# A change to a kernel

A Trainium2 kernel in raw Bass. Each change is traced through the code before it is run; then its result is given, and at the end why.

## The inputs

From the reference program:

~~~python
kernel_name = 'mk_macaron_d1_jaxref_r8_6b26a0'
_drawn_inputs = setup_inputs
def setup_inputs(seed: int=0):
    np.random.seed(seed)
    _w = jnp.asarray
    def _L0_attn_setup():
        import jax, jax.numpy as jnp
        import numpy as np
        HEADS = 8
        BLOCK = 32
        key = jax.random.key(seed)
        ks = jax.random.split(key, 4)
        b, n, d, f = (4, 512, 128, 128)
        x = jax.random.normal(ks[0], (b, n, d), dtype=jnp.float32)
        w_qkv = jax.random.normal(ks[1], (3 * d, d), dtype=jnp.float32) * d ** (-0.5)
        w_out = jax.random.normal(ks[2], (d, d), dtype=jnp.float32) * d ** (-0.5)
        b_out = jnp.zeros((d,), dtype=jnp.float32)
        proj = jax.random.normal(ks[3], (HEADS, d // HEADS, f), dtype=jnp.float32) * (d // HEADS) ** (-0.5)
        return {'x': x, 'w_qkv': w_qkv, 'w_out': w_out, 'b_out': b_out, 'proj': proj}
    _L0_attn_in = _L0_attn_setup()
    def _L0_ffn_setup():
        import jax, jax.numpy as jnp
        import numpy as np
        HIDDEN = 128
        INTER = 512
        key = jax.random.key(seed)
        k1, k2, k3, k4, k5 = jax.random.split(key, 5)
        hidden_states = jax.random.normal(k1, (4, 256, HIDDEN), dtype=jnp.float32)
        W1 = jax.random.normal(k2, (HIDDEN, INTER), dtype=jnp.float32) * (1.0 / np.sqrt(HIDDEN))
        b1 = jax.random.normal(k3, (INTER,), dtype=jnp.float32) * 0.02
        W2 = jax.random.normal(k4, (INTER, HIDDEN), dtype=jnp.float32) * (1.0 / np.sqrt(INTER))
        b2 = jax.random.normal(k5, (HIDDEN,), dtype=jnp.float32) * 0.02
        return {'hidden_states': hidden_states, 'W1': W1, 'b1': b1, 'W2': W2, 'b2': b2}
    _L0_ffn_in = _L0_ffn_setup()
    _d = {'L0_attn_x': _L0_attn_in['x'], 'L0_attn_w_qkv': _L0_attn_in['w_qkv'], 'L0_attn_w_out': _L0_attn_in['w_out'], 'L0_attn_b_out': _L0_attn_in['b_out'], 'L0_attn_proj': _L0_attn_in['proj'], 'L0_ffn_W1': _L0_ffn_in['W1'], 'L0_ffn_b1': _L0_ffn_in['b1'], 'L0_ffn_W2': _L0_ffn_in['W2'], 'L0_ffn_b2': _L0_ffn_in['b2']}
    _x0 = _d['L0_attn_x']
    _d['L0_attn_x'] = jax.random.normal(jax.random.fold_in(jax.random.key(seed), 1), (4, 512, 128), dtype=_x0.dtype)
    del _x0
    return _d
def setup_inputs(seed=0):
    import zlib
    import numpy as np
    out = dict(_drawn_inputs(seed))
    spreads = {'L0_attn_b_out': (0.0, 0.1)}
    factors = {'L0_attn_proj': 4.806, 'L0_ffn_b1': 5.173, 'L0_ffn_b2': 3.11}
    for name, (base, spread) in spreads.items():
        noise = np.random.default_rng([zlib.crc32(name.encode()), seed]).standard_normal(out[name].shape)
        drawn = base * np.exp(spread * noise) if base else spread * noise
        out[name] = jnp.asarray(drawn.astype(out[name].dtype))
    for name, factor in factors.items():
        out[name] = (out[name] * factor).astype(out[name].dtype)
    return out
~~~

## The kernel

This version passes the check below.

~~~python
from contextlib import ExitStack
import concourse.bass as bass
from concourse import mybir
F32 = mybir.dt.float32
F32R = mybir.dt.float32r
ALU = mybir.AluOpType
ACT = mybir.ActivationFunctionType
P = 128
D = 128
INTER = 512
NI = INTER // P
HEADS = 8
HD = D // HEADS
F = 128
BLOCK = 32
CHUNK = 512
NT = CHUNK // P
NB = P // BLOCK
VW = HD + 1
ROWS = 4 * HD
GROUP = 2
NG = HEADS // GROUP
FEAT_BUFS = 3
EPS = 1e-5
Z_EPS = 1e-8
def macaron_kernel(nc, x, w_qkv, w_out, b_out, proj, W1, b1, W2, b2, out):
    B, N, _ = x.shape
    NC = B * N // CHUNK
    x_chunks = x.rearrange("b n d -> (b n) d").rearrange("(c t p) d -> c p t d", p=P, t=NT)
    out_chunks = out.rearrange("b n d -> (b n) d").rearrange("(c t p) d -> c p t d", p=P, t=NT)
    with ExitStack() as ctx:
        def sb(name, shape, dt=F32):
            return ctx.enter_context(nc.sbuf_tensor(name, shape, dt))
        def sem(name):
            return ctx.enter_context(nc.semaphore(name))
        w1 = sb("w1", [P, INTER])
        w1_hi = sb("w1_hi", [P, INTER], F32R)
        w1_lo = sb("w1_lo", [P, INTER], F32R)
        w2 = sb("w2", [P, NI, D])
        wqkv_rows = sb("wqkv_rows", [P, 3, D])
        wqk_hi = sb("wqk_hi", [P, 2, D], F32R)
        wqk_lo = sb("wqk_lo", [P, 2, D], F32R)
        wv_hi = sb("wv_hi", [P, D], F32R)
        wv_lo = sb("wv_lo", [P, D], F32R)
        wout_rows = sb("wout_rows", [P, D])
        woutT = sb("woutT", [P, D])
        proj_rows = sb("proj_rows", [ROWS, HEADS, F])
        proj_round = sb("proj_round", [ROWS, HEADS, F], F32R)
        proj_packed = sb("proj_packed", [ROWS + 1, HEADS, F], F32R)
        bias_rows = sb("bias_rows", [NI + 1, D])
        bias_cols = sb("bias_cols", [P, NI + 1])
        bout_bc = sb("bout_bc", [P, D])
        ident = sb("ident", [P, P])
        minus_half = sb("minus_half", [P, NT])
        minus_one = sb("minus_one", [P, 1])
        x_in = sb("x_in", [P, NT, D])
        x1 = sb("x1", [P, NT, D])
        x1_bout = sb("x1_bout", [P, NT, D])
        x2 = sb("x2", [P, NT, D])
        x3 = sb("x3", [P, NT, D])
        stats = [sb(f"stats{k}", [P, NT, 6]) for k in range(3)]
        gap = [sb(f"gap{k}", [P, NT]) for k in range(3)]
        gap_sq = [sb(f"gap_sq{k}", [P, NT]) for k in range(3)]
        both = [sb(f"both{k}", [P, NT, 2]) for k in range(3)]
        spread = [sb(f"spread{k}", [P, NT]) for k in range(3)]
        mean = [sb(f"mean{k}", [P, NT]) for k in range(3)]
        var_eps = [sb(f"var_eps{k}", [P, NT]) for k in range(3)]
        rstd = [sb(f"rstd{k}", [P, NT]) for k in range(3)]
        xn = [sb(f"xn{k}", [P, NT, D]) for k in range(3)]
        xnT_hi = [sb(f"xnT_hi{k}", [P, CHUNK], F32R) for k in range(3)]
        xnT_lo = [sb(f"xnT_lo{k}", [P, CHUNK], F32R) for k in range(3)]
        hidden = [sb(f"hidden{k}", [P, NI, CHUNK]) for k in range(2)]
        yT = [sb(f"yT{k}", [P, CHUNK]) for k in range(2)]
        qk_hi = sb("qk_hi", [P, 2, CHUNK], F32R)
        qk_lo = sb("qk_lo", [P, 2, CHUNK], F32R)
        qk_packed = sb("qk_packed", [ROWS + 1, 2, HEADS, CHUNK], F32R)
        expo = sb("expo", [P, 2, 2, CHUNK])
        feat = sb("feat", [P, FEAT_BUFS, 2, CHUNK])
        scores_sb = sb("scores_sb", [P, 2, GROUP, NT, BLOCK])
        v_blocks = sb("v_blocks", [P, NT, HEADS, NB, VW])
        z = sb("z", [P, 2, HEADS // 2, NB])
        z_inv = sb("z_inv", [P, 2, HEADS // 2, NB])
        attn = sb("attn", [P, NB, HEADS, HD])
        attnT = sb("attnT", [P, NT, NB, BLOCK])
        wide = [ctx.enter_context(nc.psum_tensor(f"wide{i}", [P, 2, CHUNK], F32)) for i in range(2)]
        S = [ctx.enter_context(nc.psum_tensor(f"S{i}", [P, CHUNK], F32))[:, :] for i in range(2)]
        O = ctx.enter_context(nc.psum_tensor("O", [P, 2, CHUNK], F32))
        w_loaded = [sem(f"w_loaded{i}") for i in range(7)]
        x_loaded = sem("x_loaded")
        qk_moved = sem("qk_moved")
        stored = sem("stored")
        pool_set = sem("pool_set")
        w_act = sem("w_act")
        consts = sem("consts")
        w_turned = sem("w_turned")
        w_split = sem("w_split")
        turned = [sem(f"turned{k}") for k in range(3)]
        hidden_sum = [sem(f"hidden_sum{k}") for k in range(2)]
        y_sum = [sem(f"y_sum{k}") for k in range(2)]
        y_turned = [sem(f"y_turned{k}") for k in range(2)]
        qk_sum = sem("qk_sum")
        v_sum = sem("v_sum")
        t_sum = sem("t_sum")
        scored = sem("scored")
        mixed = sem("mixed")
        attn_turned = sem("attn_turned")
        out_sum = sem("out_sum")
        exp_done = sem("exp_done")
        scores_out = sem("scores_out")
        xn_hi = [sem(f"xn_hi{k}") for k in range(3)]
        hidden_ready = [sem(f"hidden_ready{k}") for k in range(2)]
        y_ready = [sem(f"y_ready{k}") for k in range(2)]
        qk_hi_ready = sem("qk_hi_ready")
        v_ready = sem("v_ready")
        attnT_ready = sem("attnT_ready")
        stat_part = [sem(f"stat_part{k}") for k in range(3)]
        xn_ready = [sem(f"xn_ready{k}") for k in range(3)]
        xn_lo = [sem(f"xn_lo{k}") for k in range(3)]
        feat_ready = sem("feat_ready")
        z_part = sem("z_part")
        attn_ready = sem("attn_ready")
        x1_ready = sem("x1_ready")
        x2_ready = sem("x2_ready")
        x3_ready = sem("x3_ready")
        qk_lo_ready = sem("qk_lo_ready")
        rstd_ready = [sem(f"rstd_ready{k}") for k in range(3)]
        x1_bout_ready = sem("x1_bout_ready")
        W_W1, W_QKV, W_BIAS, W_W2, W_PROJ, W_OUT, W_BOUT = range(7)
        def wait(eng, semaphore, count):
            if not isinstance(count, int) or count > 0:
                eng.wait_ge(semaphore, count)
        block = ctx.enter_context(nc.Block())
        def schedule(eng, step):
            step(0, True, None)
            with eng.Fori(1, NC - 1) as c:
                step(c, True, True)
            step(NC - 1, None, True)
        @block.sync
        def _(sp):
            def load_x(c):
                wait(sp, x1_ready, c)
                sp.dma_start(x_in[:, :, :], x_chunks[c]).then_inc(x_loaded, 16)
            def move_qk(c):
                wait(sp, qk_hi_ready, c + 1)
                for s in range(2):
                    for r in (0, 2 * HD):
                        sp.dma_start(qk_packed[r:r + HD, s, :, :].bitcast(F32),
                                     qk_hi[:, s, :].bitcast(F32)).then_inc(qk_moved, 16)
                wait(sp, qk_lo_ready, c + 1)
                for s in range(2):
                    for r in (HD, 3 * HD):
                        sp.dma_start(qk_packed[r:r + HD, s, :, :].bitcast(F32),
                                     qk_lo[:, s, :].bitcast(F32)).then_inc(qk_moved, 16)
            def store(c):
                wait(sp, x3_ready, c + 1)
                sp.dma_start(out_chunks[c], x3[:, :, :]).then_inc(stored, 16)
            def step(c, ffn_a, ffn_b):
                if ffn_a is not None:
                    load_x(c + 1)
                    move_qk(c + 1)
                if ffn_b is not None:
                    store(c - 1)
            load_x(0)
            sp.dma_start(w1[:, :], W1).then_inc(w_loaded[W_W1], 16)
            sp.dma_start(wqkv_rows[:, :, :], w_qkv.rearrange("(s r) d -> r s d", s=3)).then_inc(w_loaded[W_QKV], 16)
            sp.dma_start(w2[:, :, :], W2.rearrange("(i p) d -> p i d", p=P)).then_inc(w_loaded[W_W2], 16)
            move_qk(0)
            schedule(sp, step)
            store(NC - 1)
            sp.wait_ge(stored, 16 * NC)
        @block.tensor
        def _(pe):
            def turn_normed(k, c, bank):
                for t in range(NT):
                    wait(pe, xn_ready[k], NT * c + t + 1)
                    mm = pe.transpose(bank[:, t * P:(t + 1) * P], xn[k][:, t, :], ident[:, :])
                mm.then_inc(turned[k], 1)
            def split_product(bank, w_hi, w_lo, k, tokens=slice(0, CHUNK)):
                pe.matmul(bank, w_hi, xnT_hi[k][:, tokens], start=True, stop=False)
                pe.matmul(bank, w_lo, xnT_hi[k][:, tokens], start=False, stop=False)
                return pe.matmul(bank, w_hi, xnT_lo[k][:, tokens], start=False, stop=True)
            def ffn_up(k, half, pair):
                for i in range(2):
                    cols = slice((2 * half + i) * P, (2 * half + i + 1) * P)
                    split_product(pair[:, i, :], w1_hi[:, cols], w1_lo[:, cols], 2 * k).then_inc(hidden_sum[k], 1)
            def ffn_down(k, c, bank):
                for i in range(NI):
                    wait(pe, hidden_ready[k], NI * c + i + 1)
                    mm = pe.matmul(bank, w2[:, i, :], hidden[k][:, i, :], start=(i == 0), stop=(i == NI - 1))
                mm.then_inc(y_sum[k], 1)
            def turn_y(k, c, bank):
                wait(pe, y_ready[k], c + 1)
                for t in range(NT):
                    mm = pe.transpose(bank[:, t * P:(t + 1) * P], yT[k][:, t * P:(t + 1) * P], ident[:, :])
                mm.then_inc(y_turned[k], 1)
            def qk_product(c):
                wait(pe, xn_hi[1], c + 1)
                wait(pe, xn_lo[1], c + 1)
                for s in range(2):
                    mm = split_product(wide[0][:, s, :], wqk_hi[:, s, :], wqk_lo[:, s, :], 1)
                mm.then_inc(qk_sum, 1)
            def v_product(c):
                for t in range(NT):
                    bank, tokens = wide[1][:, 0, t * D:(t + 1) * D], slice(t * P, (t + 1) * P)
                    pe.matmul(bank, xnT_hi[1][:, tokens], wv_hi[:, :], start=True, stop=False)
                    pe.matmul(bank, xnT_hi[1][:, tokens], wv_lo[:, :], start=False, stop=False)
                    mm = pe.matmul(bank, xnT_lo[1][:, tokens], wv_hi[:, :], start=False, stop=True)
                mm.then_inc(v_sum, 1)
            def feature_product(c, h):
                for s in range(2):
                    mm = pe.matmul(wide[h % 2][:, s, :], proj_packed[:, h, :], qk_packed[:, s, h, :],
                                   start=True, stop=True)
                mm.then_inc(t_sum, 1)
            def score(c, h):
                g = h // GROUP
                wait(pe, feat_ready, HEADS * c + h + 1)
                for t in range(NT):
                    for j in range(NB):
                        tok = slice(t * P + j * BLOCK, t * P + (j + 1) * BLOCK)
                        col = ((h % GROUP) * NT + t) * BLOCK
                        mm = pe.matmul(S[g % 2][j * BLOCK:(j + 1) * BLOCK, col:col + BLOCK],
                                       feat[:, h % FEAT_BUFS, 1, tok], feat[:, h % FEAT_BUFS, 0, tok],
                                       start=True, stop=True)
                mm.then_inc(scored, 1)
            def mix(c, g):
                wait(pe, scores_out, NG * c + g + 1)
                for hh in range(GROUP):
                    h = g * GROUP + hh
                    col = (h % (HEADS // 2)) * NB * VW
                    for t in range(NT):
                        mm = pe.matmul(O[t * BLOCK:(t + 1) * BLOCK, h // (HEADS // 2), col:col + NB * VW],
                                       scores_sb[:, g % 2, hh, t, :],
                                       v_blocks[:, t, h, :, :].rearrange("p j w -> p (j w)"),
                                       start=True, stop=True)
                mm.then_inc(mixed, 1)
            def turn_attn(c, bank):
                wait(pe, attn_ready, 2 * c + 2)
                for j in range(NB):
                    mm = pe.transpose(bank[:, j * P:(j + 1) * P],
                                      attn[:, j, :, :].rearrange("p h d -> p (h d)"), ident[:, :])
                mm.then_inc(attn_turned, 1)
            def out_product(c, bank):
                wait(pe, attnT_ready, c + 1)
                for t in range(NT):
                    mm = pe.matmul(bank[:, t * D:(t + 1) * D],
                                   attnT[:, t, :, :].rearrange("p j q -> p (j q)"), woutT[:, :],
                                   start=True, stop=True)
                mm.then_inc(out_sum, 1)
            def step(c, ffn_a, ffn_b):
                O0, O1 = O[:, 0, :], O[:, 1, :]
                wait(pe, qk_moved, 8 * 16 * (c + 1))
                wait(pe, qk_lo_ready, c + 1)
                feature_product(c, 0)
                wait(pe, v_ready, NB * (c + 1))
                feature_product(c, 1)
                wait(pe, x3_ready, c - 1)
                score(c, 0)
                wait(pe, feat_ready, HEADS * c + 1)
                feature_product(c, 2)
                score(c, 1)
                if ffn_b is not None:
                    wait(pe, y_ready[1], c - 1)
                    turn_normed(2, c - 1, O1)
                wait(pe, feat_ready, HEADS * c + 2)
                feature_product(c, 3)
                wait(pe, attnT_ready, c)
                score(c, 2)
                if ffn_a is not None:
                    wait(pe, xn_lo[2], c)
                    turn_normed(0, c + 1, O1)
                wait(pe, feat_ready, HEADS * c + 3)
                feature_product(c, 4)
                score(c, 3)
                if ffn_a is not None:
                    wait(pe, xn_lo[0], c + 2)
                    wait(pe, feat_ready, HEADS * c + 4)
                    ffn_up(0, 0, wide[1])
                wait(pe, x2_ready, c)
                mix(c, 0)
                if ffn_a is not None:
                    wait(pe, feat_ready, HEADS * c + 5)
                    ffn_up(0, 1, wide[0])
                    wait(pe, hidden_ready[0], NI * (c + 1) + 2)
                else:
                    wait(pe, feat_ready, HEADS * c + 4)
                feature_product(c, 5)
                wait(pe, scores_out, NG * c + 1)
                score(c, 4)
                if ffn_a is not None:
                    wait(pe, hidden_ready[0], NI * (c + 1) + 4)
                else:
                    wait(pe, feat_ready, HEADS * c + 5)
                feature_product(c, 6)
                score(c, 5)
                if ffn_a is not None:
                    ffn_down(0, c + 1, O1)
                mix(c, 1)
                wait(pe, feat_ready, HEADS * c + 6)
                feature_product(c, 7)
                wait(pe, scores_out, NG * c + 2)
                score(c, 6)
                if ffn_a is not None:
                    turn_y(0, c + 1, O1)
                score(c, 7)
                if ffn_a is not None:
                    wait(pe, x1_ready, c + 2)
                else:
                    wait(pe, xn_lo[2], c)
                mix(c, 2)
                if ffn_b is not None:
                    wait(pe, xn_lo[2], c)
                    wait(pe, feat_ready, HEADS * c + 7)
                    ffn_up(1, 0, wide[0])
                    wait(pe, feat_ready, HEADS * c + 8)
                    ffn_up(1, 1, wide[1])
                mix(c, 3)
                if ffn_a is not None:
                    wait(pe, scores_out, NG * c + 3)
                    turn_normed(1, c + 1, S[0])
                    if ffn_b is not None:
                        wait(pe, hidden_ready[1], NI * (c - 1) + 2)
                    else:
                        wait(pe, feat_ready, HEADS * c + 7)
                    qk_product(c + 1)
                wait(pe, scores_out, NG * c + 4)
                turn_attn(c, S[1])
                if ffn_b is not None:
                    ffn_down(1, c - 1, O1)
                out_product(c, O0)
                if ffn_a is not None:
                    if ffn_b is not None:
                        wait(pe, hidden_ready[1], NI * c)
                    else:
                        wait(pe, feat_ready, HEADS * c + 8)
                    v_product(c + 1)
                if ffn_b is not None:
                    wait(pe, xn_lo[1], c + 2 if ffn_a is not None else c + 1)
                    wait(pe, scores_out, NG * c + 3)
                    turn_y(1, c - 1, S[0])
            pe.wait_ge(consts, 1)
            turn_normed(0, 0, O[:, 1, :])
            pe.wait_ge(w_loaded[W_BIAS], 32)
            pe.transpose(S[0][:, 0:NI + 1], bias_rows[:, :], ident[0:NI + 1, 0:NI + 1]).then_inc(w_turned, 1)
            pe.wait_ge(w_loaded[W_QKV], 16)
            for s in range(3):
                pe.transpose(wide[1][:, 0, s * D:(s + 1) * D], wqkv_rows[:, s, :], ident[:, :])
            pe.wait_ge(w_loaded[W_OUT], 16)
            pe.transpose(wide[1][:, 0, 3 * D:4 * D], wout_rows[:, :], ident[:, :]).then_inc(w_turned, 1)
            pe.wait_ge(w_split, 2)
            pe.wait_ge(xn_lo[0], 1)
            ffn_up(0, 0, wide[0])
            pe.wait_ge(w_split, 9)
            ffn_up(0, 1, wide[1])
            pe.wait_ge(w_loaded[W_W2], 16)
            ffn_down(0, 0, O[:, 1, :])
            turn_y(0, 0, O[:, 0, :])
            turn_normed(1, 0, S[0])
            qk_product(0)
            v_product(0)
            pe.wait_ge(w_split, 14)
            pe.wait_ge(consts, 6)
            schedule(pe, step)
            pe.wait_ge(y_ready[1], NC - 1)
            turn_normed(2, NC - 1, O[:, 1, :])
            pe.wait_ge(xn_lo[2], NC)
            ffn_up(1, 0, wide[0])
            ffn_up(1, 1, wide[1])
            pe.wait_ge(x2_ready, NC)
            ffn_down(1, NC - 1, O[:, 0, :])
            turn_y(1, NC - 1, O[:, 1, :])
        @block.scalar
        def _(act):
            def normed_hi(k, c, bank):
                wait(act, turned[k], c + 1)
                if k == 1:
                    wait(act, v_sum, c)
                else:
                    wait(act, hidden_sum[k // 2], NI * c)
                nc.scalar.copy(xnT_hi[k][:, :], bank).then_inc(xn_hi[k], 1)
            def relu(k, c, i, bank):
                wait(act, hidden_sum[k], NI * c + i + 1)
                wait(act, y_sum[k], c)
                nc.scalar.activation(hidden[k][:, i, :], bank, ACT.Relu,
                                     bias=bias_cols[:, i:i + 1]).then_inc(hidden_ready[k], 1)
            def y_out(k, c, bank):
                wait(act, y_sum[k], c + 1)
                wait(act, y_turned[k], c)
                nc.scalar.activation(yT[k][:, :], bank, ACT.Identity, bias=bias_cols[:, NI:NI + 1],
                                     scale=0.5).then_inc(y_ready[k], 1)
            def exp(c, h):
                wait(act, t_sum, HEADS * c + h + 1)
                wait(act, feat_ready, HEADS * c + h - 1)
                nc.scalar.activation(expo[:, h % 2, :, :], wide[h % 2][:, :, :], ACT.Exp,
                                     bias=minus_one[:, 0:1]).then_inc(exp_done, 1)
            def scores_copy(c, g):
                wait(act, scored, HEADS * c + GROUP * (g + 1))
                wait(act, mixed, NG * c + g - 1)
                nc.scalar.copy(scores_sb[:, g % 2, :, :, :].rearrange("p h t q -> p (h t q)"),
                               S[g % 2][:, 0:GROUP * NT * BLOCK]).then_inc(scores_out, 1)
            def qk_copy(c):
                wait(act, qk_sum, c + 1)
                wait(act, qk_moved, 8 * 16 * c)
                nc.scalar.copy(qk_hi[:, :, :], wide[0][:, :, :]).then_inc(qk_hi_ready, 1)
            def v_copy(c):
                wait(act, v_sum, c + 1)
                wait(act, mixed, NG * c)
                for j in range(NB):
                    rows = slice(j * BLOCK, (j + 1) * BLOCK)
                    nc.scalar.copy(v_blocks[rows, :, :, j, 0:HD].rearrange("p t h d -> p (t h) d"),
                                   wide[1][rows, 0, :].rearrange("p (th d) -> p th d", d=HD)).then_inc(v_ready, 1)
            def step(c, ffn_a, ffn_b):
                exp(c, 0)
                exp(c, 1)
                exp(c, 2)
                scores_copy(c, 0)
                if ffn_b is not None:
                    normed_hi(2, c - 1, O[:, 1, :])
                exp(c, 3)
                if ffn_a is not None:
                    normed_hi(0, c + 1, O[:, 1, :])
                exp(c, 4)
                scores_copy(c, 1)
                if ffn_a is not None:
                    relu(0, c + 1, 0, wide[1][:, 0, :])
                    relu(0, c + 1, 1, wide[1][:, 1, :])
                    relu(0, c + 1, 2, wide[0][:, 0, :])
                    relu(0, c + 1, 3, wide[0][:, 1, :])
                exp(c, 5)
                exp(c, 6)
                scores_copy(c, 2)
                if ffn_a is not None:
                    y_out(0, c + 1, O[:, 1, :])
                exp(c, 7)
                scores_copy(c, 3)
                if ffn_b is not None:
                    relu(1, c - 1, 0, wide[0][:, 0, :])
                    relu(1, c - 1, 1, wide[0][:, 1, :])
                    relu(1, c - 1, 2, wide[1][:, 0, :])
                    relu(1, c - 1, 3, wide[1][:, 1, :])
                if ffn_a is not None:
                    normed_hi(1, c + 1, S[0][:, :])
                    qk_copy(c + 1)
                wait(act, attn_turned, c + 1)
                wait(act, out_sum, c)
                nc.scalar.copy(attnT[:, :, :, :].rearrange("p t j q -> p j t q"),
                               S[1][:, :].rearrange("p (j t q) -> p j t q", j=NB, t=NT)).then_inc(attnT_ready, 1)
                if ffn_b is not None:
                    y_out(1, c - 1, O[:, 1, :])
                if ffn_a is not None:
                    v_copy(c + 1)
            act.dma_start(bias_rows[0:NI, :], b1.rearrange("(i p) -> i p", p=P)).then_inc(w_loaded[W_BIAS], 16)
            act.dma_start(bias_rows[NI:NI + 1, :], b2.rearrange("(a d) -> a d", a=1)).then_inc(w_loaded[W_BIAS], 16)
            act.dma_start(wout_rows[:, :], w_out).then_inc(w_loaded[W_OUT], 16)
            for r in range(0, ROWS, HD):
                act.dma_start(proj_rows[r:r + HD, :, :], proj.rearrange("h d f -> d h f")).then_inc(w_loaded[W_PROJ], 16)
            act.dma_start(bout_bc[:, :], b_out.rearrange("(a d) -> a d", a=1).broadcast_to([P, D])).then_inc(w_loaded[W_BOUT], 16)
            normed_hi(0, 0, O[:, 1, :])
            act.wait_ge(w_turned, 1)
            nc.scalar.copy(bias_cols[:, 0:NI], S[0][:, 0:NI])
            nc.scalar.mul(bias_cols[:, NI:NI + 1], S[0][:, NI:NI + 1], 0.5).then_inc(w_act, 1)
            act.wait_ge(w_act, 1)
            for i in range(NI):
                relu(0, 0, i, wide[i // 2][:, i % 2, :])
            y_out(0, 0, O[:, 1, :])
            normed_hi(1, 0, S[0][:, :])
            qk_copy(0)
            act.wait_ge(consts, 6)
            v_copy(0)
            schedule(act, step)
            normed_hi(2, NC - 1, O[:, 1, :])
            for i in range(NI):
                relu(1, NC - 1, i, wide[i // 2][:, i % 2, :])
            y_out(1, NC - 1, O[:, 0, :])
        @block.vector
        def _(dve):
            def norm_stats(k, c, src):
                base = 4 * c
                for t in range(NT):
                    bn = nc.vector.bn_stats(stats[k][:, t, :], src[:, t, :])
                bn.then_inc(stat_part[k], 1)
                even, odd = stats[k][:, :, 0:3], stats[k][:, :, 3:6]
                wait(dve, stat_part[k], base + 1)
                nc.vector.tensor_tensor(gap[k][:, :], even[:, :, 1], odd[:, :, 1], ALU.subtract)
                nc.vector.tensor_tensor(both[k][:, :, :], even[:, :, 1:3], odd[:, :, 1:3], ALU.add).then_inc(stat_part[k], 1)
                wait(dve, stat_part[k], base + 2)
                nc.vector.tensor_tensor(gap_sq[k][:, :], gap[k][:, :], gap[k][:, :], ALU.mult)
                nc.vector.tensor_scalar(mean[k][:, :], both[k][:, :, 0], 0.5, None, ALU.mult)
                nc.vector.tensor_scalar(spread[k][:, :], both[k][:, :, 1], 1.0 / D, EPS, ALU.mult, ALU.add).then_inc(stat_part[k], 1)
                wait(dve, stat_part[k], base + 3)
                nc.vector.scalar_tensor_tensor(out=var_eps[k][:, :], in0=gap_sq[k][:, :], scalar=0.25,
                                               in1=spread[k][:, :], op0=ALU.mult, op1=ALU.add).then_inc(stat_part[k], 1)
            def norm_apply(k, c, src):
                wait(dve, rstd_ready[k], c + 1)
                wait(dve, turned[k], c)
                for t in range(NT):
                    nc.vector.tensor_scalar(xn[k][:, t, :], src[:, t, :], mean[k][:, t:t + 1],
                                            rstd[k][:, t:t + 1], ALU.subtract, ALU.mult).then_inc(xn_ready[k], 1)
            def normed_lo(k, c, bank):
                wait(dve, xn_hi[k], c + 1)
                nc.vector.tensor_tensor(xnT_lo[k][:, :], bank, xnT_hi[k][:, :].bitcast(F32),
                                        ALU.subtract).then_inc(xn_lo[k], 1)
            def feature(c, h):
                wait(dve, exp_done, HEADS * c + h + 1)
                wait(dve, scored, HEADS * c + h + 1 - FEAT_BUFS if h >= FEAT_BUFS else HEADS * c)
                nc.vector.scalar_tensor_tensor(
                    out=feat[:, h % FEAT_BUFS, :, :], in0=expo[:, h % 2, :, :], scalar=1.0,
                    in1=wide[h % 2][:, :, :], op0=ALU.min, op1=ALU.max).then_inc(feat_ready, 1)
            def divide(c, half):
                n = HEADS // 2
                sums = O[:, half, 0:n * NB * VW].rearrange("p (h j w) -> p h j w", h=n, j=NB)
                wait(dve, mixed, NG * c + 2 * (half + 1))
                nc.vector.tensor_scalar(z[:, half, :, :], sums[:, :, :, HD], Z_EPS, None,
                                        ALU.add).then_inc(z_part, 1)
                wait(dve, z_part, 4 * c + 2 * half + 1)
                nc.vector.reciprocal(z_inv[:, half, :, :], z[:, half, :, :]).then_inc(z_part, 1)
                wait(dve, z_part, 4 * c + 2 * half + 2)
                wait(dve, attn_turned, c)
                nc.vector.tensor_tensor(
                    attn[:, :, n * half:n * (half + 1), :].rearrange("p j h d -> p h j d"),
                    sums[:, :, :, 0:HD],
                    z_inv[:, half, :, :].rearrange("p h (j a) -> p h j a", a=1).broadcast_to([P, n, NB, HD]),
                    ALU.mult).then_inc(attn_ready, 1)
            def step(c, ffn_a, ffn_b):
                O0, O1 = O[:, 0, :], O[:, 1, :]
                feature(c, 0)
                if ffn_b is not None:
                    norm_apply(2, c - 1, x2)
                feature(c, 1)
                if ffn_a is not None:
                    wait(dve, x_loaded, 16 * (c + 2))
                    norm_stats(0, c + 1, x_in)
                feature(c, 2)
                if ffn_a is not None:
                    norm_apply(0, c + 1, x_in)
                if ffn_b is not None:
                    normed_lo(2, c - 1, O1)
                feature(c, 3)
                if ffn_a is not None:
                    normed_lo(0, c + 1, O1)
                feature(c, 4)
                feature(c, 5)
                feature(c, 6)
                divide(c, 0)
                feature(c, 7)
                if ffn_a is not None:
                    wait(dve, y_turned[0], c + 2)
                    wait(dve, x1_bout_ready, c + 1)
                    add_residual(x1, x_in, O1, x1_ready)
                    wait(dve, x1_ready, c + 2)
                    norm_stats(1, c + 1, x1)
                    norm_apply(1, c + 1, x1)
                divide(c, 1)
                if ffn_a is not None:
                    normed_lo(1, c + 1, S[0][:, :])
                    qk_lo_part(c + 1)
                wait(dve, out_sum, c + 1)
                wait(dve, x1_bout_ready, c + 1)
                if ffn_b is not None:
                    wait(dve, y_turned[1], c)
                    wait(dve, stored, 16 * (c - 1))
                    add_residual(x3, x2, S[0], x3_ready)
                wait(dve, x3_ready, c)
                add_residual(x2, x1_bout, O0, x2_ready)
                wait(dve, x2_ready, c + 1)
                norm_stats(2, c, x2)
            def add_residual(dst, src, bank, ready):
                nc.vector.tensor_tensor(dst[:, :, :].rearrange("p t d -> p (t d)"),
                                        src[:, :, :].rearrange("p t d -> p (t d)"), bank,
                                        ALU.add).then_inc(ready, 1)
            def qk_lo_part(c):
                wait(dve, qk_hi_ready, c + 1)
                wait(dve, qk_moved, 8 * 16 * c)
                nc.vector.tensor_tensor(qk_lo[:, :, :], wide[0][:, :, :], qk_hi[:, :, :].bitcast(F32),
                                        ALU.subtract).then_inc(qk_lo_ready, 1)
            dve.wait_ge(x_loaded, 16)
            norm_stats(0, 0, x_in)
            dve.wait_ge(w_loaded[W_W1], 16)
            nc.vector.tensor_copy(w1_hi[:, :], w1[:, :]).then_inc(w_split, 1)
            dve.wait_ge(w_split, 1)
            nc.vector.tensor_tensor(w1_lo[:, :], w1[:, :], w1_hi[:, :].bitcast(F32), ALU.subtract).then_inc(w_split, 1)
            norm_apply(0, 0, x_in)
            normed_lo(0, 0, O[:, 1, :])
            dve.wait_ge(w_turned, 2)
            turned_w = wide[1][:, 0, :].rearrange("p (s c) -> p s c", c=D)
            for s in range(2):
                nc.vector.tensor_copy(wqk_hi[:, s, :].rearrange("p (d h) -> p d h", h=HEADS),
                                      turned_w[:, s, :].rearrange("p (h d) -> p d h", h=HEADS)).then_inc(w_split, 1)
            nc.vector.tensor_copy(wv_hi[:, :], turned_w[:, 2, :]).then_inc(w_split, 1)
            dve.wait_ge(w_split, 5)
            for s in range(2):
                nc.vector.tensor_tensor(wqk_lo[:, s, :].rearrange("p (d h) -> p d h", h=HEADS),
                                        turned_w[:, s, :].rearrange("p (h d) -> p d h", h=HEADS),
                                        wqk_hi[:, s, :].rearrange("p (d h) -> p d h", h=HEADS).bitcast(F32),
                                        ALU.subtract).then_inc(w_split, 1)
            nc.vector.tensor_tensor(wv_lo[:, :], turned_w[:, 2, :], wv_hi[:, :].bitcast(F32),
                                    ALU.subtract).then_inc(w_split, 1)
            nc.vector.tensor_copy(woutT[:, :], turned_w[:, 3, :]).then_inc(w_split, 1)
            dve.wait_ge(w_loaded[W_PROJ], 16 * 4)
            nc.vector.tensor_copy(proj_round[:, :, :], proj_rows[:, :, :]).then_inc(w_split, 1)
            nc.vector.tensor_copy(proj_packed[0:2 * HD, :, :], proj_rows[0:2 * HD, :, :]).then_inc(w_split, 1)
            dve.wait_ge(w_split, 10)
            nc.vector.tensor_tensor(proj_packed[2 * HD:ROWS, :, :], proj_rows[2 * HD:ROWS, :, :],
                                    proj_round[2 * HD:ROWS, :, :].bitcast(F32), ALU.subtract).then_inc(w_split, 1)
            nc.vector.memset(proj_packed[ROWS:ROWS + 1, :, :].bitcast(F32), 1.0).then_inc(w_split, 1)
            nc.vector.memset(qk_packed[ROWS:ROWS + 1, :, :, :].bitcast(F32), 1.0).then_inc(w_split, 1)
            dve.wait_ge(y_turned[0], 1)
            add_residual(x1, x_in, O[:, 0, :], x1_ready)
            dve.wait_ge(x1_ready, 1)
            norm_stats(1, 0, x1)
            norm_apply(1, 0, x1)
            normed_lo(1, 0, S[0][:, :])
            qk_lo_part(0)
            schedule(dve, step)
            norm_apply(2, NC - 1, x2)
            normed_lo(2, NC - 1, O[:, 1, :])
            dve.wait_ge(y_turned[1], NC)
            dve.wait_ge(stored, 16 * (NC - 1))
            add_residual(x3, x2, O[:, 1, :], x3_ready)
        @block.gpsimd
        def _(pool):
            def reciprocal_root(k, c):
                wait(pool, stat_part[k], 4 * (c + 1))
                wait(pool, xn_ready[k], NT * c)
                nc.gpsimd.tensor_tensor(rstd[k][:, :], var_eps[k][:, :], minus_half[:, :], ALU.pow).then_inc(rstd_ready[k], 1)
            def add_bout(c):
                wait(pool, x1_ready, c + 1)
                wait(pool, x2_ready, c)
                nc.gpsimd.tensor_tensor(x1_bout[:, :, :], x1[:, :, :],
                                        bout_bc[:, :].rearrange("p (a d) -> p a d", a=1).broadcast_to([P, NT, D]),
                                        ALU.add).then_inc(x1_bout_ready, 1)
            def step(c, ffn_a, ffn_b):
                if ffn_a is not None:
                    reciprocal_root(0, c + 1)
                    reciprocal_root(1, c + 1)
                    add_bout(c + 1)
                reciprocal_root(2, c)
            nc.gpsimd.memset(minus_half[:, :], -0.5).then_inc(pool_set, 1)
            nc.gpsimd.memset(ident[:, :], 0.0).then_inc(pool_set, 1)
            pool.wait_ge(pool_set, 2)
            nc.gpsimd.affine_select(out=ident[:, :], in_=ident[:, :], compare_op=ALU.not_equal, fill=1.0,
                                    base=0, pattern=[[-1, P]], channel_multiplier=1).then_inc(consts, 1)
            reciprocal_root(0, 0)
            nc.gpsimd.memset(minus_one[:, :], -1.0)
            nc.gpsimd.memset(v_blocks[:, :, :, :, :], 0.0).then_inc(consts, 1)
            pool.wait_ge(consts, 2)
            for j in range(NB):
                nc.gpsimd.memset(v_blocks[j * BLOCK:(j + 1) * BLOCK, :, :, j, HD:VW], 1.0).then_inc(consts, 1)
                pool.wait_ge(consts, 3 + j)
            pool.wait_ge(w_loaded[W_BOUT], 16)
            reciprocal_root(1, 0)
            add_bout(0)
            schedule(pool, step)
_INS = ['L0_attn_x', 'L0_attn_w_qkv', 'L0_attn_w_out', 'L0_attn_b_out', 'L0_attn_proj',
        'L0_ffn_W1', 'L0_ffn_b1', 'L0_ffn_W2', 'L0_ffn_b2']
def kernel(**inputs):
    import numpy as _np
    import concourse.bacc as _bacc
    from concourse import mybir as _mybir
    from concourse.bass_utils import run_bass_kernel_spmd as _run
    nc = _bacc.Bacc("TRN2", target_bir_lowering=False, num_devices=1)
    arrays, args = {}, []
    for name in _INS:
        a = _np.ascontiguousarray(inputs[name])
        arrays[f"in_{name}_dram"] = a
        args.append(nc.dram_tensor(f"in_{name}_dram", a.shape, _mybir.dt.from_np(a.dtype), kind="ExternalInput").ap())
    shape = inputs['L0_attn_x'].shape
    args.append(nc.dram_tensor("out_0_dram", shape, _mybir.dt.from_np(_np.dtype("float32")), kind="ExternalOutput").ap())
    macaron_kernel(nc, *args)
    r = _run(nc, [arrays], core_ids=[0])
    return r.results[0]["out_0_dram"]
~~~

## The check

Each version is built for the chip and then run in the instruction-level simulator with its race detector on. The run must end, and the outputs must be finite and agree with the reference within bounds. A version can fail by a data race, a semaphore race, a deadlock, NaN or inf, wrong values, a read of memory that it has not written, or a refusal by the build. The simulator fills memory that was never written with NaN and refuses most reads of bytes that still belong to an earlier tile.

## Change 1, to the kernel above

~~~diff
--- before.py
+++ after.py
@@ -253,13 +253,12 @@
                 feature_product(c, 0)
                 wait(pe, v_ready, NB * (c + 1))
                 feature_product(c, 1)
-                wait(pe, x3_ready, c - 1)
+                wait(pe, x2_ready, c)
                 score(c, 0)
                 wait(pe, feat_ready, HEADS * c + 1)
                 feature_product(c, 2)
                 score(c, 1)
                 if ffn_b is not None:
-                    wait(pe, y_ready[1], c - 1)
                     turn_normed(2, c - 1, O1)
                 wait(pe, feat_ready, HEADS * c + 2)
                 feature_product(c, 3)
@@ -275,7 +274,6 @@
                     wait(pe, xn_lo[0], c + 2)
                     wait(pe, feat_ready, HEADS * c + 4)
                     ffn_up(0, 0, wide[1])
-                wait(pe, x2_ready, c)
                 mix(c, 0)
                 if ffn_a is not None:
                     wait(pe, feat_ready, HEADS * c + 5)
@@ -372,19 +370,13 @@
         def _(act):
             def normed_hi(k, c, bank):
                 wait(act, turned[k], c + 1)
-                if k == 1:
-                    wait(act, v_sum, c)
-                else:
-                    wait(act, hidden_sum[k // 2], NI * c)
                 nc.scalar.copy(xnT_hi[k][:, :], bank).then_inc(xn_hi[k], 1)
             def relu(k, c, i, bank):
                 wait(act, hidden_sum[k], NI * c + i + 1)
-                wait(act, y_sum[k], c)
                 nc.scalar.activation(hidden[k][:, i, :], bank, ACT.Relu,
                                      bias=bias_cols[:, i:i + 1]).then_inc(hidden_ready[k], 1)
             def y_out(k, c, bank):
                 wait(act, y_sum[k], c + 1)
-                wait(act, y_turned[k], c)
                 nc.scalar.activation(yT[k][:, :], bank, ACT.Identity, bias=bias_cols[:, NI:NI + 1],
                                      scale=0.5).then_inc(y_ready[k], 1)
             def exp(c, h):
@@ -491,7 +483,6 @@
                                                in1=spread[k][:, :], op0=ALU.mult, op1=ALU.add).then_inc(stat_part[k], 1)
             def norm_apply(k, c, src):
                 wait(dve, rstd_ready[k], c + 1)
-                wait(dve, turned[k], c)
                 for t in range(NT):
                     nc.vector.tensor_scalar(xn[k][:, t, :], src[:, t, :], mean[k][:, t:t + 1],
                                             rstd[k][:, t:t + 1], ALU.subtract, ALU.mult).then_inc(xn_ready[k], 1)
@@ -557,7 +548,8 @@
                 wait(dve, x1_bout_ready, c + 1)
                 if ffn_b is not None:
                     wait(dve, y_turned[1], c)
-                    wait(dve, stored, 16 * (c - 1))
+                    if ffn_a is None:
+                        wait(dve, stored, 16 * (c - 1))
                     add_residual(x3, x2, S[0], x3_ready)
                 wait(dve, x3_ready, c)
                 add_residual(x2, x1_bout, O0, x2_ready)
@@ -620,7 +612,6 @@
         def _(pool):
             def reciprocal_root(k, c):
                 wait(pool, stat_part[k], 4 * (c + 1))
-                wait(pool, xn_ready[k], NT * c)
                 nc.gpsimd.tensor_tensor(rstd[k][:, :], var_eps[k][:, :], minus_half[:, :], ALU.pow).then_inc(rstd_ready[k], 1)
             def add_bout(c):
                 wait(pool, x1_ready, c + 1)
@@ -634,6 +625,8 @@
                     reciprocal_root(1, c + 1)
                     add_bout(c + 1)
                 reciprocal_root(2, c)
+                if ffn_b is not None:
+                    wait(pool, stored, 16 * c)
             nc.gpsimd.memset(minus_half[:, :], -0.5).then_inc(pool_set, 1)
             nc.gpsimd.memset(ident[:, :], 0.0).then_inc(pool_set, 1)
             pool.wait_ge(pool_set, 2)
~~~

### Trace

1. Hunks in diff order.
- PE step: `x3_ready >= c-1` before `score(c, 0)` becomes `x2_ready >= c` (S[0], O).
- PE step: `y_ready[1] >= c-1` before `turn_normed(2, c-1, O1)` goes (bank O1).
- PE step: `x2_ready >= c` before `mix(c, 0)` goes (bank O0).
- ACT `normed_hi`: waits on `v_sum` and `hidden_sum` go (xnT_hi).
- ACT `relu`: wait on `y_sum` goes (hidden).
- ACT `y_out`: wait on `y_turned` goes (yT).
- DVE `norm_apply`: wait on `turned` goes (xn).
- DVE step: the `stored` wait remains only when `ffn_a is None` (x3).
- Pool `reciprocal_root`: wait on `xn_ready` goes (rstd).
- Pool step: new `wait(pool, stored, 16 * c)` at the end when `ffn_b` is set.

2. Trips. B*N = 2048 and CHUNK = 512, so NC = 4: step(0) without ffn_b, loop c = 1 and 2, step(3) without ffn_a, then epilogues.

3. Can `score(c, 0)` overwrite S[0] while `add_residual(x3, x2, S[0], x3_ready)` of step c-1 reads it? In DVE step c-1 the lines are that add, `wait(dve, x3_ready, c-1)`, then `add_residual(x2, x1_bout, O0, x2_ready)`, which raises x2_ready to c. At c = 2: the x3 add gives 1, DVE waits for 1, the x2 add gives 2, and PE waits for 2. The new wait implies the old one. At c = 1 no x3 add has run and x2_ready 1 comes from step 0. At c = 3, x2_ready 3 follows x3_ready 2. Closed.

4. Can `turn_normed(2, c-1, O1)` overwrite O1 under `y_out(1, c-2, O1)`? x2_ready c follows the x3 add of step c-1, which waited `y_turned[1] >= c-1`. That count comes from `turn_y(1, c-2, S[0])`, behind `wait(pe, y_ready[1], c-1)`. At c = 2, y_ready[1] >= 1 is therefore established. At c = 1 the old count was zero.

5. `mix(c, 0)` writes O0, read by the x2 add of step c-1. The unconditional earlier wait on x2_ready c precedes it in the PE stream. Does the earlier position make a cycle? The x2 add of step c-1 needs out_sum c, y_turned[1] c-1 and x1_bout_ready c. All PE parts are at the end of PE step c-1, and x1_bout_ready c comes from an earlier Pool step. No instruction after `score(c, 0)` is needed. Closed.

6. Does ACT overwrite xnT_hi[k] while PE reads the previous chunk? `wait(act, turned[k], c+1)` remains. For k = 0, `ffn_up(0, ...)` of chunk 1 is in step 0 and `turn_normed(0, 2, O1)` in step 1. For k = 2, chunk 0's `ffn_up(1, ...)` is in step 1 and `turn_normed(2, 1, O1)` in step 2. For k = 1, `v_product(1)` is in step 0 and `turn_normed(1, 2, S[0])` in step 1. The Trainium skill's TensorE page says matmuls complete in program order, LDWEIGHTS being pulled ahead only; the stationary operands here are weights, and xnT_hi is moving for the FFN.

7. Step 6 needs a correction for `v_product`, where `xnT_hi[1][:, tokens]` is the stationary operand. Its LDWEIGHTS still precedes its own matmul, which completes before the later transpose, so the read has ended when turned[1] rises. The other reader of xnT_hi is DVE `normed_lo`. PE waits `xn_lo[k]` before `ffn_up` and in `qk_product`, before the next transpose of that k, so turned[k] carries that read too. xnT_lo is written after xn_hi c+1, hence after the same PE point. Closed.

8. `relu(k, c, i)` overwrites hidden[k], read by `ffn_down(k, c-1)`. Its wait `hidden_sum[k] >= NI*c+i+1` needs an `ffn_up` of chunk c. For k = 0, `ffn_down(0, 1, O1)` is in step 0 and chunk 2's `ffn_up` in step 1. For k = 1, `ffn_down(1, 0, O1)` is in step 1 and chunk 1's `ffn_up` in step 2; chunk 3's is in the epilogue. PE order closes it.

9. `y_out(k, c)` overwrites yT[k], read by `turn_y(k, c-1)`. y_sum[k] c+1 comes from `ffn_down(k, c)`. `turn_y(0, 0)` is in the prologue, before chunk 1's down product in step 0. `turn_y(1, 0)` ends step 1, before `ffn_down(1, 1)` in step 2. `turn_y(1, 2)` ends step 3, before the epilogue's `ffn_down(1, 3)`. Closed.

10. `norm_apply(k, c)` overwrites xn[k], read by `turn_normed(k, c-1)`. Has DVE learnt turned[k] c by another path? `normed_lo(k, c-1)` stands earlier on DVE and waits `xn_hi[k] >= c`; ACT raised that after waiting turned[k] c. k = 0: `normed_lo(0, 1)` in step 0, apply of chunk 2 in step 1. k = 1: the lo of chunk 1 ends step 0, apply of chunk 2 in step 1. k = 2: both in step 1 for chunk 0, apply of chunk 1 in step 2. Epilogue: `normed_lo(2, 2)` in step 3 precedes `norm_apply(2, 3)`. Closed.

11. rstd[k]: Pool writes chunk c while DVE may read chunk c-1? `wait(pool, stat_part[k], 4*(c+1))` needs the last increment of `norm_stats(k, c)`. That function is traced after `norm_apply(k, c-1)` for each k: step c for k = 2 begins with the apply of c-1 and ends with the stats of c. The Trainium skill calls the VectorE queue strict FIFO, the next op starting after the pipe empties, and each stats stage also waits on its predecessor's increment. The reads of rstd are over.

12. x3: DVE step c writes chunk c-1 while the store of c-2 may still read. The need is stored >= 16(c-1). c = 1: nothing stored. c = 2: Pool ends step 1 with stored >= 16, then runs `reciprocal_root(0, 3)`, giving rstd_ready[0] = 4. DVE step 2's `norm_apply(0, 3)` waits for 4, ahead of its x3 add. So the store of chunk 0 has finished. c = 3: `ffn_a is None` holds, and DVE waits 32 itself. Epilogue: 48 itself. Closed.

13. Can two stores share `stored` in flight, letting mixed increments meet a wait? Store(1) needs x3_ready 2, written after stored 16 by step 12; store(2) follows DVE's wait for 32; store(3) follows 48. Never two in flight. Pool may reach its wait for 32 or 48 late, but the next store can only start after that full count, so the later increments do not stand in for missing ones.

14. Does the Pool wait deadlock? At the end of Pool step 1 it needs store(0), which needs the x3 add in DVE step 1. The Pool results that DVE needs up to there are rstd_ready[0] 3, rstd_ready[1] 3 and x1_bout_ready 2, all raised earlier in Pool's stream. SP first does `load_x(2)` and `move_qk(2)`; the latter needs qk_lo_ready 3, raised in DVE step 1 before the x3 add. `reciprocal_root(2, c)` in Pool needs only `norm_stats(2, c)`, whose x2 add does not wait on Pool further. In step 3 the wait is 48, met by store(2) in SP step 3. It ends.

15. Every dropped wait is implied by a remaining chain. The riskiest is the x3 overwrite in step 2, closed by the Pool wait on `stored` followed by `rstd_ready[0]` in `norm_apply(0, c + 1, x_in)`. Arithmetic and operands are unchanged. The forecast is a pass.

Verdict before the run: it passes the check (chance of passing: 93 in 100).

### Result

The version passed the check.

## Why change 1 passed

A near version failed with a data race:

~~~text
RaceCondition: Single-core race (core 0)
WRITE(x3) without proper synchronization with prior op READ(x3) that updates stored to 32, but this WRITE only waited on stored >= 16. The prior op is SDMA packets on HWDGE queue of SP (qSPDynamicHW) engines 0,1,2,3,4,5,6,7,8,9,10,11,12,13,14,15 (#40 on engine 0).
Prior Instruction I-110 :  SP DMACopy out=[dt.float32@out_0_dram_set:R[SP_tmp_108][[128, 128], [16384, 4], [1, 128]], R64[SP_bcreg1_lo:SP_bcreg1_hi]] in=[dt.float32@x3_set:[[512, 128], [128, 4], [1, 128]], R64[SP_bcreg1_lo:SP_bcreg1_hi]] queue=qSPDynamicHW mode=Copy oob_is_err=True cce_op=AluOpType.bypass single_packet=False ant_dge_precooked=True  update:S[stored]+=16
[cut]
~~~

From that version to this one:

~~~diff
--- before.py
+++ after.py
@@ -549,4 +549,6 @@
                 if ffn_b is not None:
                     wait(dve, y_turned[1], c)
+                    if ffn_a is None:
+                        wait(dve, stored, 16 * (c - 1))
                     add_residual(x3, x2, S[0], x3_ready)
                 wait(dve, x3_ready, c)
~~~

NC is 4. The likeliest break is x3: `add_residual(x3, x2, S[0], x3_ready)` in step c must follow the store of chunk c-2, so it needs `stored >= 16 * (c - 1)`.

At c = 2 the need is 16. Pool ends step 1 with `wait(pool, stored, 16 * c)`, then raises `rstd_ready[0]` to 4 in step 2, and DVE waits for that in `norm_apply(0, c + 1, x_in)` before the add.

At c = 3 the need is 32. Pool waits for 32 at the end of step 2, but `ffn_a` is None in step 3, so there is no such `norm_apply`. The `rstd_ready[2] >= 3` taken in `norm_apply(2, c - 1, x2)` was raised before that Pool wait. Only `wait(dve, stored, 16 * (c - 1))` under `if ffn_a is None:` orders this write.

The near version lacks exactly those two lines. Its message says the prior read "updates stored to 32" while the write "only waited on stored >= 16": store(1) against the x3 write of step 3, as the counts show. The rule, from the message, is that a write to x3 must be ordered after the DMA's full increment. The skill's DMA page agrees that only the full count shows the transfer has finished.

The trace in hindsight. The forecast was right. Step 12 decided it: Pool's 16 reaches DVE through `rstd_ready[0]` = 4 at c = 2, and DVE waits for 32 itself at c = 3. The near run supports the need for that second wait.

Step 14 gives an incomplete list: "The Pool results that DVE needs up to there are rstd_ready[0] 3, rstd_ready[1] 3 and x1_bout_ready 2". DVE step 1 also needs `rstd_ready[2]` 1, for `norm_apply(2, 0, x2)`. Pool raises it in step 0, so the absence of a deadlock still holds.

Step 7 rightly corrects step 6 on `v_product`. The pass settles, for the checker, the doubts about the other dropped waits; it says nothing about a chip.

To carry over. When a direct wait is replaced by one relayed through another engine's semaphore, check every trip, above all a peeled last step where the instruction that receives the relay is left out, and compare the count relayed with the count needed.
